# A change to a kernel

A Trainium2 kernel in raw Bass. Each change is traced through the code before it is run; then its result is given, and at the end why.

## The inputs

From the reference program:

~~~python
kernel_name = 'mk_hybrid_d1_jaxref_r8_484a71'
~~~

The reference program's inputs, by name, type and shape:

~~~text
L0_attn_a_x: float32 [4, 256, 512]
L0_attn_a_w_attn: float32 [1536, 512]
L0_attn_a_w_proj: float32 [512, 512]
L0_attn_a_adapter_wte: float32 [10, 512]
L0_attn_a_gating: float32 [1]
L0_attn_b_in_proj_w: float32 [18560, 512]
L0_attn_b_conv_w: float32 [10240, 1, 4]
L0_attn_b_conv_b: float32 [10240]
L0_attn_b_dt_bias: float32 [128]
L0_attn_b_A_log: float32 [128]
L0_attn_b_D: float32 [128]
L0_attn_b_norm_w: float32 [8192]
L0_attn_b_out_w: float32 [512, 8192]
L0_ffn_weight: float32 [512, 512]
L0_ffn_bias: float32 [512]
L0_ffn_centroids: float32 [64, 512]
L0_ffn_assignments: int32 [512]
~~~

## The kernel

This version passes the check below. Parts that the changes do not touch are left out, as marked.

~~~python
from contextlib import ExitStack
import numpy as np
import concourse.bass as bass
from concourse import mybir
F32 = mybir.dt.float32
F32R = mybir.dt.float32r
BF16 = mybir.dt.bfloat16
I32 = mybir.dt.int32
ALU = mybir.AluOpType
ACT = mybir.ActivationFunctionType
AX = mybir.AxisListType
P = 128
B, T, C = 4, 256, 512
ROWS = B * T
NT = ROWS // P
KT = C // P
EPS = 1e-5
MASKED = -1e30
HEADS, HD = 32, 16
SLOT = 32
# ... lines 21 to 23 left out
NCL = 64
THRESHOLD = 0.01
TEMPERATURE = 0.1
MH, MP, MN, MG, MK = 128, 64, 128, 8, 4
PAIRS = MH // 2 // MG
# ... lines 29 to 32 left out
def at_least(engine, semaphore, value):
    if isinstance(value, int) and value <= 0:
        return
    engine.wait_ge(semaphore, value)
# ... lines 37 to 40 left out
def layernorm_rstd(pool, t, mv, mhalf, s, base):
    pool.wait_ge(s["stat"], 2 * (base + t + 1))
    pool.tensor_scalar(mv[:, t, 1:2], mv[:, t, 1:2], EPS, None, ALU.add).then_inc(s["veps"], 1)
    pool.wait_ge(s["veps"], base + t + 1)
    pool.tensor_tensor(mv[:, t, 1:2], mv[:, t, 1:2], mhalf[:, 0:1], ALU.pow).then_inc(s["rstd"], 1)
    pool.wait_ge(s["rstd"], base + t + 1)
# ... lines 47 to 58 stand in the diff
    ln.s = {k: sh.sem(f"{tag}_{k}") for k in ("stat", "veps", "rstd", "shift", "xn", "turned", "hi", "lo")}
    def stats_dve(dve, t):
        layernorm_stats(nc, dve, sh.x, t, ln.stats, ln.mv, ln.s, 0)
    def rstd_pool(pool, t):
        layernorm_rstd(pool, t, ln.mv, sh.mhalf, ln.s, 0)
    def normalize_act(act, t):
        act.wait_ge(ln.s["shift"], t + 1)
        at_least(act, ln.s["turned"], t - 1)
        act.activation(ln.xn[:, t % 2, :], sh.x[:, t, :], ACT.Identity, scale=ln.mv[:, t, 1:2],
                       bias=ln.mv[:, t, 0:1]).then_inc(ln.s["xn"], 1)
    def turn_pe(pe, t):
        pe.wait_ge(ln.s["xn"], t + 1)
        at_least(pe, ln.s["lo"], t + 1 - banks)
        for k in range(KT):
            last = pe.transpose(sh.ps[:, ln.bank0 + t % banks, k * P:(k + 1) * P],
                                ln.xn[:, t % 2, k * P:(k + 1) * P], sh.ident[:, :])
        last.then_inc(ln.s["turned"], 1)
    def place(t):
        return slice((t % ln.n) * P, (t % ln.n + 1) * P)
    def psum(t):
        return sh.ps[:, ln.bank0 + t % banks, :].rearrange("p (k c) -> p k c", k=KT)
    def hi_act(act, t):
        act.wait_ge(ln.s["turned"], t + 1)
        act.copy(ln.hi[:, :, place(t)], psum(t)).then_inc(ln.s["hi"], 1)
    def lo_dve(dve, t):
        dve.wait_ge(ln.s["hi"], t + 1)
        dve.tensor_tensor(ln.lo[:, :, place(t)], psum(t), ln.hi[:, :, place(t)].bitcast(F32),
                          ALU.subtract).then_inc(ln.s["lo"], 1)
    ln.stats_dve, ln.rstd_pool, ln.normalize_act = stats_dve, rstd_pool, normalize_act
    ln.turn_pe, ln.hi_act, ln.lo_dve, ln.place = turn_pe, hi_act, lo_dve, place
    return ln
def three_pass(pe, out, lhs, rhs, tiles=KT):
    for k in range(tiles):
        (lh, ll), (rh, rl) = lhs(k), rhs(k)
        pe.matmul(out, lh, rh, start=(k == 0), stop=False)
        pe.matmul(out, lh, rl, start=False, stop=False)
        last = pe.matmul(out, ll, rh, start=False, stop=(k == tiles - 1))
    return last
def build_attention(nc, sh, ins):
    with ExitStack() as ctx:
        def sb(name, shape, dt=F32):
            return ctx.enter_context(nc.sbuf_tensor("att_" + name, shape, dt))
        sem = lambda name: sh.sem("att_" + name)
        ps, x = sh.ps, sh.x
# ... lines 103 to 115 left out
        def isb(name, shape, dt=F32):
            return inner.enter_context(nc.sbuf_tensor("att_" + name, shape, dt))
        with inner:
# ... lines 119 to 121 left out
            NRAW = 4
            wq_raw = isb("w_raw", [P, NRAW, C])
            wq_hi, wq_lo = isb("w_hi", [P, 3, KT, C], F32R), isb("w_lo", [P, 3, KT, C], F32R)
            cos, sin = isb("cos", [P, 2, HD]), isb("sin", [P, 2, HD])
            rows = isb("rows", [P, 2, 2, HEADS, SLOT])
# ... lines 127 to 132 left out
            made, misc = sem("made"), sem("misc_in")
            pool_padded, dve_padded = sem("pool_padded"), sem("dve_padded")
            w_hi_done, w_lo_pool, w_lo_dve = sem("w_hi_done"), sem("w_lo_pool"), sem("w_lo_dve")
            pre_done = sem("pre_done")
            proj, roped, rope_added, v_done = sem("proj"), sem("roped"), sem("rope_added"), sem("v_done")
            turned, turn_out = sem("turned"), sem("turn_out")
# ... lines 139 to 473 left out
        w_raw = sb("wp_raw", [P, 2, C])
        w_hi, w_lo = sb("wp_hi", [P, KT, C], F32R), sb("wp_lo", [P, KT, C], F32R)
# ... lines 476 to 486 left out
        aux, aux_free = sem("aux_filled"), sem("aux_free")
# ... lines 488 to 509 left out
        first_use, n_aux = {}, 0
# ... lines 511 to 619 left out
        def _(pe):
# ... lines 621 to 642 left out
            def run(stage, t):
# ... lines 644 to 656 left out
                for part in range(uses[stage]):
# ... lines 658 to 684 left out
                    last.then_inc(aux, 1)
            run("m_turn", 0)
            run("m_turn", 1)
            for i in range(n_steps):
# ... lines 689 to 692 left out
                    run(*job)
                if 0 <= i - LAG < NI:
# ... lines 695 to 873 stand in the diff
RAW = 3
WCOLS = len(CONVS) * (MK + 1) + PAIRS
AUX = ([("out", 0, i) for i in range(2)] + [("cb", b) for b in range(B)] + [("out", 0, i) for i in (2, 3)]
# ... lines 877 to 879 left out
def stream_order():
    tile = {"g": lambda g, k: g * PAIRS + k, "x": lambda g, k: NXT + g * PAIRS + k,
            "b": lambda g, k: 2 * NXT + g, "c": lambda g, k: 2 * NXT + MG + g}
    order = [2 * NXT + 2 * MG, tile["b"](0, 0), tile["c"](0, 0), tile["x"](0, 0), tile["g"](0, 0)]
    for g in range(MG):
        for kind, k in NEXT:
            gg, kk = (g + 1, 0) if kind in "bc" or k == PAIRS else (g, k)
# ... lines 887 to 893 stand in the diff
        sem = lambda name: sh.sem("mix_" + name)
        ps, x = sh.ps, sh.x
        w_stream, wo_stream = ins["w_in_stream"], ins["w_out_T"]
        cum_rows = nc.dram_tensor("cum_rows", (MH, ROWS), F32, kind="Internal").ap()
        xnT_hi = sb("xnT_hi", [P, KT, ROWS], F32R)
        xnT_lo = sb("xnT_lo", [P, KT, ROWS], F32R)
        consts = sb("consts", [P, MG, WCOLS])
        lead_w = sb("lead_w", [P, 3 * (MK + 1)])
        norm_w = sb("norm_w", [P, MG, PAIRS])
# ... lines 903 to 909 stand in the diff
            if n == 3:
                pool.wait_ge(projected, 2)
            pool.wait_ge(w_arrived[n % RAW], 16)
            raw = w_raw[:, n % RAW, :].rearrange("p (k c) -> p k c", c=P)
            pool.tensor_copy(w_hi[:, n % 2, :, :], raw).then_inc(w_hi_done, 1)
            pool.wait_ge(w_hi_done, n)
            pool.tensor_tensor(w_lo[:, n % 2, :, :], raw, w_hi[:, n % 2, :, :].bitcast(F32), ALU.subtract)\
                .then_inc(w_lo_done, 1)
        with ExitStack() as inner:
            def isb(name, shape, dt=F32):
                return inner.enter_context(nc.sbuf_tensor("mdt_" + name, shape, dt))
# ... lines 921 to 925 left out
            made, w_in, c_in, w_done = sem("dt_made"), sem("dt_w_in"), sem("dt_c_in"), sem("dt_w_done")
            proj, step, ex, moved = sem("dt_proj"), sem("dt_step"), sem("dt_exp"), sem("dt_moved")
            turned = sem("dt_turned")
# ... lines 929 to 931 left out
            def _(sp):
# ... lines 933 to 976 left out
            def _(dve):
# ... lines 978 to 1006 left out
                for n in range(4):
                    dve.wait_ge(turned, n + 1)
                    dst, scale = ((dt_rows, 1.0), (ncum_rows, -1.0))[n // 2]
# ... lines 1010 to 1012 left out
            def _(pe):
# ... lines 1014 to 1016 left out
                for half in range(2):
                    pe.wait_ge(ln.s["lo"], 4 * half + 4)
                    cols = slice(half * 512, (half + 1) * 512)
                    three_pass(pe, ps[:, half, :], lambda k: (wd_hi[:, k, :], wd_lo[:, k, :]),
                               lambda k: (xnT_hi[:, k, cols], xnT_lo[:, k, cols])).then_inc(proj, 1)
                pe.wait_ge(ex, 5)
                for n in (1, 2):
                    pe.wait_ge(w_lo_done, n)
                    for half in range(2):
                        cols = slice(half * 512, (half + 1) * 512)
                        three_pass(pe, ps[:, 2 * n - 2 + half, :],
                                   lambda k: (w_hi[:, n % 2, k, :], w_lo[:, n % 2, k, :]),
                                   lambda k: (xnT_hi[:, k, cols], xnT_lo[:, k, cols])).then_inc(projected, 1)
                for n in range(4):
                    pe.wait_ge(step, STEPS)
                    src = (dt, cum)[n // 2]
                    for j in range(4):
                        t = 4 * (n % 2) + j
                        last = pe.transpose(ps[:, 4 + n, j * P:(j + 1) * P], src[:, t * P:(t + 1) * P],
                                            sh.ident[:, :])
                    last.then_inc(turned, 1)
        wo_raw = sb("wo_raw", [P, 2, C])
        wo_hi, wo_lo = sb("wo_hi", [P, 4, C], F32R), sb("wo_lo", [P, 4, C], F32R)
# ... lines 1040 to 1046 stand in the diff
        xT = sb("xT", [P, 2, ROWS])
        x_dt = sb("x_dt", [P, NT, P])
        gated = sb("gated", [P, 2, ROWS])
        g_hi, g_lo = sb("g_hi", [P, 4, ROWS], F32R), sb("g_lo", [P, 4, ROWS], F32R)
        square = sb("square", [P, ROWS])
# ... lines 1052 to 1055 left out
        u = sb("u", [P, NT, C])
        wo_arrived = [sem(f"wo_arrived{n}") for n in range(2)]
# ... lines 1058 to 1063 stand in the diff
        aux, aux_free, u_read = sem("aux"), sem("aux_free"), sem("u_read")
# ... lines 1065 to 1070 stand in the diff
        def n_conv(g, item):
            return LEAD - 2 + len(CONVS) * g + CONVS.index(item)
        def n_gate(g, k):
            return 1 + PAIRS * g + k - 1
        def bank_of(item):
            return 2 * (NEXT.index(item) % 2)
# ... lines 1077 to 1082 stand in the diff
            return LEAD_AUX + len(AUX_FIRST) - len(AUX) + len(AUX) * g + AUX.index(use)
        TAIL = n_aux(MG, AUX[0]) - 2
        def slots_free(g, k):
            k0 = k - k % 2
            return n_aux(g, ("out", k0 - 1, 3)) + 1 if k0 else n_aux(g, AUX[0]) - 2
# ... lines 1088 to 1100 left out
        def _(sp):
            def load_w(n, at):
                at_least(sp, w_lo_done, n - RAW)
                sp.dma_start(w_raw[:, at % RAW, :], w_stream[bass.ds(n, 1), :, :]).then_inc(w_arrived[at % RAW], 16)
# ... lines 1105 to 1108 left out
            def load_spread(g, k, a):
                head = GHEADS * g + 2 * k + a
                at_least(sp, exped, head - 1)
                row = cum_rows[bass.ds(head, 1), :].broadcast_to([P, ROWS]).rearrange("p (b t) -> p b t", t=T)
                sp.dma_start(spread[:, a, :, 0:T], row).then_inc(spread_in[a], 16)
                sp.dma_start(spread[:, a, :, T:BLK], row[:, :, P:T]).then_inc(spread_in[a], 16)
            def body(g, first, last):
# ... lines 1116 to 1118 left out
                    load_spread(g, 0, 1)
                w = ahead(last)
# ... lines 1121 to 1126 stand in the diff
                        load_wo(g, k + 1)
                        load_spread(g, k + 1, 0)
                    for dg, j in mine[1:]:
                        load_w(LEAD + len(NEXT) * (g + dg) + j, LEAD + j)
                    if more:
                        load_spread(g, k + 1, 1)
                for dg, j in w[2 * PAIRS:]:
                    load_w(LEAD + len(NEXT) * (g + dg) + j, LEAD + j)
# ... lines 1135 to 1140 stand in the diff
                if not (isinstance(n, int) and n < 3):
                    pool.wait_ge(projected, 2 * (n - 2))
                pool.wait_ge(w_arrived[at % RAW], 16 * uses)
                raw = w_raw[:, at % RAW, :].rearrange("p (k c) -> p k c", c=P)
                one = ones1[:, 0:1].unsqueeze(2).broadcast_to([P, KT, P])
                pool.tensor_tensor(w_hi[:, at % 2, :, :], raw, one, ALU.mult).then_inc(w_hi_done, 1)
                pool.wait_ge(w_hi_done, n)
                pool.tensor_tensor(w_lo[:, at % 2, :, :], raw, w_hi[:, at % 2, :, :].bitcast(F32),
                                   ALU.subtract).then_inc(w_lo_done, 1)
# ... lines 1150 to 1153 left out
            def wo_low(g, k):
                pool.wait_ge(wo_hi_done, PAIRS * g + k + 1)
                pool.tensor_tensor(wo_lo[:, k % 4, :], wo_raw[:, k % 2, :], wo_hi[:, k % 4, :].bitcast(F32),
                                   ALU.subtract).then_inc(wo_lo_done, 1)
            def gate_pair(g, k):
                pair = PAIRS * g + k
                for half in range(2):
                    cols = slice(half * 512, (half + 1) * 512)
# ... lines 1162 to 1165 left out
                for half in range(2):
                    cols = slice(half * 512, (half + 1) * 512)
# ... lines 1168 to 1184 left out
            def body(g, first, last):
# ... lines 1186 to 1190 left out
                for k in range(PAIRS):
# ... lines 1192 to 1205 left out
                        causal(g, k + 1, 0)
                    for dg, j in mine[1:]:
# ... lines 1208 to 1213 stand in the diff
                for dg, j in w[2 * PAIRS:]:
                    split_ahead(g, dg, j)
            pool.memset(ones1[:, :], 1.0).then_inc(ones_made, 1)
            pool.wait_ge(ones_made, 1)
            for n in range(4, LEAD + 2):
                split_w(n, n, raw_uses(n))
# ... lines 1220 to 1225 stand in the diff
                act.wait_ge(projected, 2 * (n_prod - 1) + half + 1)
                act.activation(dst[:, half * 512:(half + 1) * 512], ps[:, bank + half, :], ACT.Identity,
                               scale=w, bias=bias).then_inc(tapped, 1)
# ... lines 1229 to 1231 left out
            def silu_gate(n_prod, dst):
                for half in range(2):
                    act.wait_ge(projected, 2 * (n_prod - 1) + half + 1)
                    act.activation(dst[:, half * 512:(half + 1) * 512], ps[:, 2 + half, :], ACT.Silu).then_inc(silu_g, 1)
# ... lines 1236 to 1238 left out
            def exps(g, k, a, batches):
# ... lines 1240 to 1243 left out
                for b in batches:
                    act.activation(decay[:, a, b, 0:T], spread[:, a, b, 0:T], ACT.Exp,
                                   bias=cur_ncum[:, 2 * b, hc:hc + 1])
                    last = act.activation(decay[:, a, b, T:BLK], spread[:, a, b, T:BLK], ACT.Exp,
                                          bias=cur_ncum[:, 2 * b + 1, hc:hc + 1])
# ... lines 1249 to 1275 left out
            def load_exp():
                act.activation(table[:, :], ones1[:, :], ACT.Exp)
            def body(g, first, last):
                act.wait_ge(cur_ready, g + 1)
                for k in range(PAIRS):
                    has_next = not (last and k == PAIRS - 1)
                    buf = (k + 1) % 2
                    if has_next:
                        w, bias = cur_conv(("x", k + 1))
# ... lines 1285 to 1299 left out
                    if has_next:
                        silu_conv(n_conv(g, ("x", k + 1)), xT[:, buf, :])
                        if not (first and k == 0):
                            act.wait_ge(squared, PAIRS * g + k)
                            act.wait_ge(g_lo_done, 2 * (PAIRS * g + k))
# ... lines 1305 to 1310 stand in the diff
                        w, bias = cur_conv((kind, 0))
                        for half in range(2):
                            tap0(n_product(g, (kind, 0)), dst, w, bias, half, bank_of((kind, 0)))
                    for kind, dst in (("b", bT), ("c", cT)):
# ... lines 1315 to 1321 left out
            for n, dst in ((1, bT[:, :]), (2, cT[:, :]), (3, xT[:, 0, :])):
                silu_conv(n - 1, dst)
# ... lines 1324 to 1329 stand in the diff
                dve.wait_ge(tapped, 2 * n_cv + half + 1)
                d = dst[:, half * 512:(half + 1) * 512].rearrange("p (b t) -> p b t", t=T)
                src = ps[:, bank + half, :].rearrange("p (b t) -> p b t", t=T)
                for shift in range(1, MK):
# ... lines 1334 to 1336 left out
                    dve.scalar_tensor_tensor(out=d[:, :, shift:T], in0=src[:, :, 0:T - shift],
                                             scalar=w[:, MK - 1 - shift:MK - shift], in1=d[:, :, shift:T],
                                             op0=ALU.mult, op1=ALU.add).then_inc(convolved, 1)
            def scale_x(before, first_head):
                for half in range(2):
                    dve.wait_ge(aux, before + half + 1)
                    dtb = dt_rows[:, 4 * half:4 * half + 4, bass.ds(first_head, 2)]
                    dve.tensor_tensor(x_dt[:, 4 * half:4 * half + 4, :].rearrange("p t (h c) -> p t h c", c=MP),
                                      aux_bank(half).rearrange("p (t h c) -> p t h c", t=4, c=MP),
                                      dtb.unsqueeze(3).broadcast_to([P, 4, 2, MP]), ALU.mult).then_inc(aux_free, 1)
# ... lines 1347 to 1356 left out
                    dve.tensor_copy(cb[:, b, :], aux_of(("cb", b))[:, 0:BLK]).then_inc(aux_free, 1)
            def take_out(before, i, t, fresh):
                dve.wait_ge(aux, before + i + 1)
                if fresh:
                    dve.tensor_copy(u[:, t, :], aux_bank(i)).then_inc(aux_free, 1)
                else:
                    dve.tensor_tensor(u[:, t, :], u[:, t, :], aux_bank(i), ALU.add).then_inc(aux_free, 1)
# ... lines 1364 to 1375 left out
            def add_row(t):
                return dve.scalar_tensor_tensor(out=x[:, t, :], in0=u[:, t, :], scalar=rstd[:, t:t + 1],
                                                in1=x[:, t, :], op0=ALU.mult, op1=ALU.add)
# ... lines 1379 to 1384 left out
            def body(g, first, last):
# ... lines 1386 to 1393 left out
                for k in range(PAIRS):
# ... lines 1395 to 1420 left out
                    for half in range(2):
                        dve.wait_ge(y_done, 2 * pair + half + 1)
                        cols = slice(half * 512, (half + 1) * 512)
                        dve.scalar_tensor_tensor(out=xT[:, k % 2, cols], in0=xT[:, k % 2, cols],
                                                 scalar=cur[:, d_col:d_col + 1], in1=ps[:, 4 + half, :],
                                                 op0=ALU.mult, op1=ALU.add).then_inc(y_skip, 1)
# ... lines 1427 to 1435 left out
            scale_x(0, 0)
            over_groups(dve, body)
# ... lines 1438 to 1451 stand in the diff
            def product(n, at, reader):
                pe.wait_ge(w_lo_done, n)
                kind, count = readers.pop(0)
                readers.append(reader)
                for half in range(2):
                    if kind == "conv":
                        pe.wait_ge(convolved, 6 * count + 3 * half + 3)
                    else:
                        pe.wait_ge(silu_g, 2 * count + half + 1)
                    cols = slice(half * 512, (half + 1) * 512)
                    three_pass(pe, ps[:, 2 * ((at + 1) % 2) + half, :],
                               lambda k: (w_hi[:, at % 2, k, :], w_lo[:, at % 2, k, :]),
                               lambda k: (xnT_hi[:, k, cols], xnT_lo[:, k, cols])).then_inc(projected, 1)
# ... lines 1465 to 1476 left out
            def out_rows(uses, pairs, s0, t, wait):
# ... lines 1478 to 1481 left out
                cols = slice(t * P, (t + 1) * P)
# ... lines 1483 to 1560 left out
            over_groups(pe, body)
            for t in range(NT):
# ... lines 1563 to 1568 stand in the diff
        sh.enter = ctx.enter_context
        sh.held = []
        def sem(name):
            sh.held.append(nc.alloc_semaphore(name=name))
            return sh.held[-1]
        sh.sem = sem
        sb = lambda name, shape, dt=F32: ctx.enter_context(nc.sbuf_tensor(name, shape, dt))
        sh.ps = ctx.enter_context(nc.psum_tensor("ps", [P, 8, 512], F32))
        sh.x = sb("x", [P, NT, C])
        sh.ident, sh.ident16 = sb("ident", [P, P]), sb("ident16", [P, P], BF16)
        sh.zeros = sb("zeros", [P, P], BF16)
# ... lines 1580 to 1591 stand in the diff
    angle = np.concatenate([angle, angle], axis=-1)
    place = lambda a: np.ascontiguousarray(a.astype(np.float32).reshape(2, P, HD).transpose(1, 0, 2))
    return place(np.cos(angle)), place(np.sin(angle))
def mixer_arrays(a):
    tiles = a["L0_attn_b_in_proj_w"].reshape(-1, P, KT, P).transpose(0, 3, 2, 1)
    taps = a["L0_attn_b_conv_w"].reshape(-1, P, MK)
    bias = a["L0_attn_b_conv_b"].reshape(-1, P)
# ... lines 1599 to 1637 left out
    ins, given = {}, {}
# ... lines 1639 to 1641 left out
        ins[name] = nc.dram_tensor("in_" + name, v.shape, mybir.dt.from_np(v.dtype), kind="ExternalInput").ap()
# ... lines 1643 to 1646 left out
~~~

## The check

Each version is built for the chip and then run in the instruction-level simulator with its race detector on. The run must end, and the outputs must be finite and agree with the reference within bounds. A version can fail by a data race, a semaphore race, a deadlock, NaN or inf, wrong values, a read of memory that it has not written, or a refusal by the build. The simulator fills memory that was never written with NaN and refuses most reads of bytes that still belong to an earlier tile.

## Change 1, to the kernel above

~~~diff
--- before.py
+++ after.py
@@ -47,12 +47,14 @@
     pool.tensor_scalar(mv[:, t, 0:1], mv[:, t, 0:1], mv[:, t, 1:2], -1.0, ALU.mult, ALU.mult).then_inc(s["shift"], 1)
 class Shared:
     pass
-def build_layernorm(nc, sh, ctx, tag, bank0, n=NT, into=None, banks=2):
+def build_layernorm(nc, sh, ctx, tag, bank0, n=NT, into=None, banks=2, xn=None):
     ln = Shared()
     ln.n = n
     ln.stats = ctx.enter_context(nc.sbuf_tensor(tag + "_stats", [P, NT, 6], F32))
     ln.mv = ctx.enter_context(nc.sbuf_tensor(tag + "_mv", [P, NT, 2], F32))
-    ln.xn = ctx.enter_context(nc.sbuf_tensor(tag + "_xn", [P, 2, C], F32))
+    ln.xn = xn
+    if xn is None:
+        ln.xn = ctx.enter_context(nc.sbuf_tensor(tag + "_xn", [P, 2, C], F32))
     ln.hi, ln.lo = into or [ctx.enter_context(nc.sbuf_tensor(tag + name, [P, KT, n * P], F32R))
                             for name in ("_xnT_hi", "_xnT_lo")]
     ln.bank0 = bank0
@@ -695,179 +697,210 @@
                     values(i - LAG)
                 for job in jobs[1:]:
                     run(*job)
-def build_ffn(nc, sh, ins, tag, out=None):
+SOFT = 8
+def ffn_parts(nc, sh, ctx, tag, m, ln, logit_bank, dense_banks):
+    f = Shared()
+    ps, x = sh.ps, sh.x
+    sem = lambda name: sh.sem(f"{tag}_{name}")
+    f.w_in, f.w_hi_done, f.w_lo_done = sem("w_in"), sem("w_hi_done"), sem("w_lo_done")
+    logits, sm, ex, best_T = sem("logits"), sem("softmax"), sem("exp"), sem("best_T")
+    mask_ps, masked = sem("mask_ps"), sem("masked")
+    dense, dense_read, summed = sem("dense"), sem("dense_read"), sem("summed")
+    bias_hit_ready, f.x_done = sem("bias_hit_ready"), sem("x_done")
+    LAST = 2 * SOFT + 2
+    def half_of(h):
+        return slice(4 * h, 4 * h + 4)
+    def logits_of(h):
+        return ps[:, logit_bank, 4 * h * NCL:4 * (h + 1) * NCL].rearrange("p (t c) -> p t c", c=NCL)
+    def w_high(act, k):
+        act.wait_ge(f.w_in, 16)
+        act.copy(m.w_hi[:, k, :], m.w_raw[:, k, :]).then_inc(f.w_hi_done, 1)
+    def w_low(engine, k):
+        engine.wait_ge(f.w_hi_done, k + 1)
+        engine.tensor_tensor(m.w_lo[:, k, :], m.w_raw[:, k, :], m.w_hi[:, k, :].bitcast(F32), ALU.subtract)\
+              .then_inc(f.w_lo_done, 1)
+    def row_logits(pe, t):
+        pe.wait_ge(ln.s["lo"], t + 1)
+        three_pass(pe, ps[:, logit_bank, t * NCL:(t + 1) * NCL],
+                   lambda k: (ln.hi[:, k, ln.place(t)], ln.lo[:, k, ln.place(t)]),
+                   lambda k: (sh.c_hi[:, k, :], sh.c_lo[:, k, :])).then_inc(logits, 1)
+    def dense_rows(pe, t):
+        if t == 0:
+            pe.wait_ge(f.w_lo_done, KT)
+        at_least(pe, dense_read, t - len(dense_banks) + 1)
+        three_pass(pe, ps[:, dense_banks[t % len(dense_banks)], :],
+                   lambda k: (ln.hi[:, k, ln.place(t)], ln.lo[:, k, ln.place(t)]),
+                   lambda k: (m.w_hi[:, k, :], m.w_lo[:, k, :])).then_inc(dense, 1)
+    def turn_best(pe, h):
+        pe.wait_ge(sm, SOFT * h + 6)
+        pe.transpose(ps[0:NCL, ln.bank0, h * P:(h + 1) * P], m.best[:, h, :], sh.ident[:, :]).then_inc(best_T, 1)
+    def spread_mask(pe):
+        pe.wait_ge(sm, LAST)
+        pe.matmul(ps[:, ln.bank0 + 1, :], m.chosen, sh.one_hot[:, :], start=True, stop=True).then_inc(mask_ps, 1)
+    def exp_half(act, h):
+        act.wait_ge(sm, SOFT * h + 2)
+        act.activation(m.prob[:, half_of(h), :], m.prob[:, half_of(h), :], ACT.Exp, scale=1.0 / TEMPERATURE)\
+           .then_inc(ex, 1)
+    def bias_rows(act, t):
+        if t == 0:
+            act.wait_ge(masked, 2)
+        at_least(act, summed, t - 1)
+        act.activation(m.bias_hit[:, t % 2, :], m.bias_m, ACT.Identity, scale=m.row[:, 3, t:t + 1])\
+           .then_inc(bias_hit_ready, 1)
+    def add_bias(pool, t):
+        pool.wait_ge(bias_hit_ready, t + 1)
+        pool.tensor_tensor(x[:, t, :], x[:, t, :], m.bias_hit[:, t % 2, :], ALU.add).then_inc(summed, 1)
+    def centre_half(dve, h):
+        rows = half_of(h)
+        dve.wait_ge(logits, 4 * h + 4)
+        dve.tensor_reduce(m.row[:, 0, rows], logits_of(h), AX.X, ALU.max).then_inc(sm, 1)
+        dve.wait_ge(sm, SOFT * h + 1)
+        dve.tensor_tensor(m.prob[:, rows, :], logits_of(h),
+                          m.row[:, 0, rows].unsqueeze(2).broadcast_to([P, 4, NCL]), ALU.subtract).then_inc(sm, 1)
+    def best_half(dve, h):
+        rows, prob = half_of(h), m.prob[:, half_of(h), :]
+        dve.wait_ge(ex, h + 1)
+        dve.tensor_reduce(m.row[:, 1, rows], prob, AX.X, ALU.add).then_inc(sm, 1)
+        dve.wait_ge(sm, SOFT * h + 3)
+        dve.reciprocal(m.row[:, 2, rows], m.row[:, 1, rows]).then_inc(sm, 1)
+        dve.wait_ge(sm, SOFT * h + 4)
+        dve.tensor_tensor(prob, prob, m.row[:, 2, rows].unsqueeze(2).broadcast_to([P, 4, NCL]), ALU.mult)\
+           .then_inc(sm, 1)
+        dve.wait_ge(sm, SOFT * h + 5)
+        dve.tensor_reduce(m.best[:, h, :], prob.rearrange("p t c -> p c t"), AX.X, ALU.max).then_inc(sm, 1)
+        dve.tensor_reduce(m.row[:, 0, rows], prob, AX.X, ALU.max).then_inc(sm, 1)
+        dve.wait_ge(sm, SOFT * h + 7)
+        dve.tensor_scalar(m.row[:, 3, rows], m.row[:, 0, rows], THRESHOLD, None, ALU.is_gt).then_inc(sm, 1)
+    def cluster_mask(dve):
+        dve.wait_ge(best_T, 2)
+        dve.tensor_reduce(m.best_c, ps[0:NCL, ln.bank0, 0:2 * P], AX.X, ALU.max).then_inc(sm, 1)
+        dve.wait_ge(sm, LAST - 1)
+        dve.tensor_scalar(m.chosen, sh.zeros[0:NCL, :], m.best_c[:, 0:1], THRESHOLD, ALU.add, ALU.is_gt)\
+           .then_inc(sm, 1)
+        dve.wait_ge(mask_ps, 1)
+        dve.tensor_copy(m.mask, ps[:, ln.bank0 + 1, :]).then_inc(masked, 1)
+        dve.wait_ge(masked, 1)
+        dve.tensor_tensor(m.bias_m, m.mask, sh.bias[:, :], ALU.mult).then_inc(masked, 1)
+        dve.wait_ge(masked, 2)
+    def add_dense(dve, t):
+        dve.wait_ge(dense, t + 1)
+        dve.scalar_tensor_tensor(out=m.part[:, t % 2, :], in0=ps[:, dense_banks[t % len(dense_banks)], :],
+                                 scalar=m.row[:, 3, t:t + 1], in1=m.mask, op0=ALU.mult, op1=ALU.mult)\
+           .then_inc(dense_read, 1)
+        dve.wait_ge(dense_read, t + 1)
+        dve.wait_ge(summed, t + 1)
+        dve.tensor_tensor(x[:, t, :], x[:, t, :], m.part[:, t % 2, :], ALU.add).then_inc(f.x_done, 1)
+    def rows_pe(pe, before_logits, before_mask):
+        ln.turn_pe(pe, 0)
+        for t in range(NT):
+            if t + 1 < NT:
+                ln.turn_pe(pe, t + 1)
+            if t == 0:
+                before_logits()
+            row_logits(pe, t)
+        dense_rows(pe, 0)
+        turn_best(pe, 0)
+        dense_rows(pe, 1)
+        turn_best(pe, 1)
+        dense_rows(pe, 2)
+        before_mask()
+        spread_mask(pe)
+        for t in range(3, NT):
+            dense_rows(pe, t)
+    def rows_dve(dve, row_of_x, before_mask):
+        for t in range(3):
+            row_of_x(t)
+            ln.stats_dve(dve, t)
+        for t in range(NT):
+            if t + 3 < NT:
+                row_of_x(t + 3)
+                ln.stats_dve(dve, t + 3)
+            ln.lo_dve(dve, t)
+            if t == 5:
+                centre_half(dve, 0)
+            if t == 6:
+                best_half(dve, 0)
+        centre_half(dve, 1)
+        best_half(dve, 1)
+        before_mask()
+        cluster_mask(dve)
+        for t in range(NT):
+            add_dense(dve, t)
+    def rows_act(act, between):
+        ln.normalize_act(act, 0)
+        for t in range(NT):
+            if t + 1 < NT:
+                ln.normalize_act(act, t + 1)
+            ln.hi_act(act, t)
+            if t == 6:
+                exp_half(act, 0)
+            between(t)
+        exp_half(act, 1)
+        for t in range(NT):
+            bias_rows(act, t)
+    f.w_high, f.w_low, f.add_bias = w_high, w_low, add_bias
+    f.rows_pe, f.rows_dve, f.rows_act = rows_pe, rows_dve, rows_act
+    return f
+def build_ffn(nc, sh, ins):
     with ExitStack() as ctx:
         def sb(name, shape, dt=F32):
-            return ctx.enter_context(nc.sbuf_tensor(f"{tag}_{name}", shape, dt))
-        sem = lambda name: sh.sem(f"{tag}_{name}")
-        ps, x = sh.ps, sh.x
-        ln = build_layernorm(nc, sh, ctx, tag + "_ln", 6)
-        w_raw = sb("w_raw", [P, KT, C])
-        w_hi, w_lo = sb("w_hi", [P, KT, C], F32R), sb("w_lo", [P, KT, C], F32R)
-        c_raw = sb("c_raw", [P, KT, P])
-        c_hi, c_lo = sb("c_hi", [P, KT, P], F32R), sb("c_lo", [P, KT, P], F32R)
-        bias = sb("bias", [P, C])
+            return ctx.enter_context(nc.sbuf_tensor("ffn1_" + name, shape, dt))
+        sem = lambda name: sh.sem("ffn1_" + name)
+        m = Shared()
+        m.w_raw, m.w_hi, m.w_lo = sb("w_raw", [P, KT, C]), sb("w_hi", [P, KT, C], F32R), sb("w_lo", [P, KT, C], F32R)
+        m.prob, m.row, m.best = sb("prob", [P, NT, NCL]), sb("row", [P, 4, NT]), sb("best", [P, 2, NCL])
+        m.best_c, m.chosen = sb("best_c", [NCL, 1])[:, :], sb("chosen", [NCL, P], BF16)[:, :]
+        m.mask, m.bias_m = sb("mask", [P, C])[:, :], sb("bias_m", [P, C])[:, :]
+        m.part, m.bias_hit = sb("part", [P, 2, C]), sb("bias_hit", [P, 2, C])
+        c_raw = sb("c_raw", [P, KT, NCL])
         assigned, assigned_f = sb("assigned", [NCL, C], I32), sb("assigned_f", [NCL, C])
         cluster_id = sb("cluster_id", [NCL, 1])
-        one_hot = sb("one_hot", [NCL, C], BF16)
-        logits_T = sb("logits_T", [NCL, ROWS])
-        prob = sb("prob", [P, NT, NCL])
-        row = sb("row", [P, 4, NT])
-        best = sb("best", [P, NCL])
-        best_c = sb("best_c", [NCL, 1])
-        chosen = sb("chosen", [NCL, P], BF16)
-        mask, bias_m = sb("mask", [P, C]), sb("bias_m", [P, C])
-        part, bias_hit = sb("part", [P, 2, C]), sb("bias_hit", [P, 2, C])
-        w_in, c_in, misc = sem("w_in"), sem("c_in"), sem("misc_in")
-        made, w_hi_done, w_lo_done, c_done = sem("made"), sem("w_hi_done"), sem("w_lo_done"), sem("c_done")
-        hot, logits, logits_out, turned = sem("hot"), sem("logits"), sem("logits_out"), sem("turned")
-        sm, ex, best_T, mask_ps, masked = sem("sm"), sem("exp"), sem("best_T"), sem("mask_ps"), sem("masked")
-        dense, dense_read, summed = sem("dense"), sem("dense_read"), sem("summed")
-        bias_hit_ready, x_done, stored = sem("bias_hit_ready"), sem("x_done"), sem("stored")
-        BANKS = [3, 4, 5, 0, 1]
+        c_in, misc, made, c_done, hot = sem("c_in"), sem("misc_in"), sem("made"), sem("c_done"), sem("hot")
+        ln = build_layernorm(nc, sh, ctx, "ffn1_ln", 6)
+        f = ffn_parts(nc, sh, ctx, "ffn1", m, ln, 2, (3, 4, 5, 0, 1))
         block = ctx.enter_context(nc.Block())
         @block.sync
         def _(sp):
-            sp.wait_ge(made, 1)
-            sp.dma_start(c_raw[:, :, 0:NCL], ins["centroids_T"]).then_inc(c_in, 16)
-            sp.dma_start(w_raw[:, :, :], ins["w_ffn_T"].rearrange("(k p) n -> p k n", p=P)).then_inc(w_in, 16)
+            sp.dma_start(c_raw[:, :, :], ins["centroids_T"]).then_inc(c_in, 16)
+            sp.dma_start(m.w_raw[:, :, :], ins["w_ffn_T"].rearrange("(k p) n -> p k n", p=P)).then_inc(f.w_in, 16)
             sp.dma_start(assigned[:, :], ins["assignments"].partition_broadcast(NCL)).then_inc(misc, 16)
-            sp.dma_start(bias[:, :], ins["ffn_bias"].partition_broadcast(P)).then_inc(misc, 16)
-            if out is not None:
-                for t in range(NT):
-                    sp.wait_ge(x_done, t + 1)
-                    sp.dma_start(out[t * P:(t + 1) * P, :], x[:, t, :]).then_inc(stored, 16)
-                sp.wait_ge(stored, 16 * NT)
+            sp.dma_start(sh.bias[:, :], ins["ffn_bias"].partition_broadcast(P)).then_inc(misc, 16)
         @block.gpsimd
         def _(pool):
-            pool.memset(c_raw[:, :, :], 0.0).then_inc(made, 1)
             pool.iota(cluster_id[:, :], pattern=[[0, 1]], base=0, channel_multiplier=1,
                       allow_small_or_imprecise_dtypes=True).then_inc(made, 1)
-            for t in range(4):
+            for t in range(3):
                 ln.rstd_pool(pool, t)
             pool.wait_ge(c_done, 1)
-            pool.tensor_tensor(c_lo[:, :, :], c_raw[:, :, :], c_hi[:, :, :].bitcast(F32), ALU.subtract)\
+            pool.tensor_tensor(sh.c_lo[:, :, :], c_raw[:, :, :], sh.c_hi[:, :, :].bitcast(F32), ALU.subtract)\
                 .then_inc(c_done, 1)
-            for t in range(4, NT):
+            for t in range(3, NT):
                 ln.rstd_pool(pool, t)
+            pool.wait_ge(misc, 32)
+            pool.wait_ge(made, 1)
+            pool.tensor_copy(assigned_f[:, :], assigned[:, :]).then_inc(hot, 1)
             for k in range(KT):
-                pool.wait_ge(w_hi_done, k + 1)
-                pool.tensor_tensor(w_lo[:, k, :], w_raw[:, k, :], w_hi[:, k, :].bitcast(F32), ALU.subtract)\
-                    .then_inc(w_lo_done, 1)
+                f.w_low(pool, k)
+            pool.wait_ge(hot, 1)
+            pool.tensor_scalar(sh.one_hot[:, :], assigned_f[:, :], cluster_id[:, 0:1], None, ALU.is_equal)\
+                .then_inc(hot, 1)
             for t in range(NT):
-                pool.wait_ge(bias_hit_ready, t + 1)
-                pool.tensor_tensor(x[:, t, :], x[:, t, :], bias_hit[:, t % 2, :], ALU.add).then_inc(summed, 1)
+                f.add_bias(pool, t)
         @block.scalar
         def _(act):
-            ln.normalize_act(act, 0)
-            for t in range(NT):
-                if t + 1 < NT:
-                    ln.normalize_act(act, t + 1)
-                ln.hi_act(act, t)
-                if t == 1:
+            def between(t):
+                if t == 0:
                     act.wait_ge(c_in, 16)
-                    act.copy(c_hi[:, :, :], c_raw[:, :, :]).then_inc(c_done, 1)
+                    act.copy(sh.c_hi[:, :, :], c_raw[:, :, :]).then_inc(c_done, 1)
                 if t >= NT - KT:
-                    act.wait_ge(w_in, 16)
-                    act.copy(w_hi[:, t - NT + KT, :], w_raw[:, t - NT + KT, :]).then_inc(w_hi_done, 1)
-            for half in range(2):
-                act.wait_ge(logits, half + 1)
-                act.copy(logits_T[:, half * 512:(half + 1) * 512], ps[0:NCL, half, :]).then_inc(logits_out, 1)
-            act.wait_ge(sm, 2)
-            act.activation(prob[:, :, :], prob[:, :, :], ACT.Exp, scale=1.0 / TEMPERATURE).then_inc(ex, 1)
-            act.wait_ge(masked, 2)
-            for t in range(NT):
-                at_least(act, summed, t - 1)
-                act.activation(bias_hit[:, t % 2, :], bias_m[:, :], ACT.Identity, scale=row[:, 3, t:t + 1])\
-                    .then_inc(bias_hit_ready, 1)
+                    f.w_high(act, t - NT + KT)
+            f.rows_act(act, between)
         @block.vector
         def _(dve):
-            for t in range(3):
-                ln.stats_dve(dve, t)
-            for t in range(NT):
-                if t + 3 < NT:
-                    ln.stats_dve(dve, t + 3)
-                ln.lo_dve(dve, t)
-            dve.wait_ge(misc, 32)
-            dve.wait_ge(made, 2)
-            dve.tensor_copy(assigned_f[:, :], assigned[:, :]).then_inc(hot, 1)
-            dve.wait_ge(hot, 1)
-            dve.tensor_scalar(one_hot[:, :], assigned_f[:, :], cluster_id[:, 0:1], None, ALU.is_equal)\
-                .then_inc(hot, 1)
-            lg = ps[:, 2, :].rearrange("p (t c) -> p t c", c=NCL)
-            def wide(a):
-                return a.unsqueeze(2).broadcast_to([P, NT, NCL])
-            dve.wait_ge(turned, 1)
-            dve.tensor_reduce(row[:, 0, :], lg, AX.X, ALU.max).then_inc(sm, 1)
-            dve.wait_ge(sm, 1)
-            dve.tensor_tensor(prob[:, :, :], lg, wide(row[:, 0, :]), ALU.subtract).then_inc(sm, 1)
-            dve.wait_ge(ex, 1)
-            dve.tensor_reduce(row[:, 1, :], prob[:, :, :], AX.X, ALU.add).then_inc(sm, 1)
-            dve.wait_ge(sm, 3)
-            dve.reciprocal(row[:, 2, :], row[:, 1, :]).then_inc(sm, 1)
-            dve.wait_ge(sm, 4)
-            dve.tensor_tensor(prob[:, :, :], prob[:, :, :], wide(row[:, 2, :]), ALU.mult).then_inc(sm, 1)
-            dve.wait_ge(sm, 5)
-            dve.tensor_reduce(best[:, :], prob[:, :, :].rearrange("p t c -> p c t"), AX.X, ALU.max).then_inc(sm, 1)
-            dve.tensor_reduce(row[:, 0, :], prob[:, :, :], AX.X, ALU.max).then_inc(sm, 1)
-            dve.wait_ge(sm, 7)
-            dve.tensor_scalar(row[:, 3, :], row[:, 0, :], THRESHOLD, None, ALU.is_gt).then_inc(sm, 1)
-            dve.wait_ge(best_T, 1)
-            dve.tensor_reduce(best_c[:, :], ps[0:NCL, 6, 0:P], AX.X, ALU.max).then_inc(sm, 1)
-            dve.wait_ge(sm, 9)
-            dve.tensor_scalar(chosen[:, :], sh.zeros[0:NCL, :], best_c[:, 0:1], THRESHOLD, ALU.add, ALU.is_gt)\
-                .then_inc(sm, 1)
-            dve.wait_ge(mask_ps, 1)
-            dve.tensor_copy(mask[:, :], ps[:, 7, :]).then_inc(masked, 1)
-            dve.wait_ge(masked, 1)
-            dve.tensor_tensor(bias_m[:, :], mask[:, :], bias[:, :], ALU.mult).then_inc(masked, 1)
-            dve.wait_ge(masked, 2)
-            for t in range(NT):
-                hit = row[:, 3, t:t + 1]
-                dve.wait_ge(dense, t + 1)
-                dve.scalar_tensor_tensor(out=part[:, t % 2, :], in0=ps[:, BANKS[t % 5], :], scalar=hit,
-                                         in1=mask[:, :], op0=ALU.mult, op1=ALU.mult).then_inc(dense_read, 1)
-                dve.wait_ge(dense_read, t + 1)
-                dve.wait_ge(summed, t + 1)
-                dve.tensor_tensor(x[:, t, :], x[:, t, :], part[:, t % 2, :], ALU.add).then_inc(x_done, 1)
+            f.rows_dve(dve, lambda t: None, lambda: dve.wait_ge(misc, 32))
         @block.tensor
         def _(pe):
-            def cluster_logits(half):
-                pe.wait_ge(ln.s["lo"], 4 * half + 4)
-                if half == 0:
-                    pe.wait_ge(c_done, 2)
-                cols = slice(half * 512, (half + 1) * 512)
-                three_pass(pe, ps[:, half, :], lambda k: (c_hi[:, k, :], c_lo[:, k, :]),
-                           lambda k: (ln.hi[:, k, cols], ln.lo[:, k, cols])).then_inc(logits, 1)
-            def dense_rows(t):
-                if t == 0:
-                    pe.wait_ge(w_lo_done, KT)
-                if t == 3:
-                    pe.wait_ge(logits_out, 2)
-                at_least(pe, dense_read, t - 4)
-                three_pass(pe, ps[:, BANKS[t % 5], :],
-                           lambda k: (ln.hi[:, k, t * P:(t + 1) * P], ln.lo[:, k, t * P:(t + 1) * P]),
-                           lambda k: (w_hi[:, k, :], w_lo[:, k, :])).then_inc(dense, 1)
-            for t in range(NT):
-                ln.turn_pe(pe, t)
-                if t == 5:
-                    cluster_logits(0)
-            cluster_logits(1)
-            pe.wait_ge(logits_out, 2)
-            for t in range(NT):
-                last = pe.transpose(ps[:, 2, t * NCL:(t + 1) * NCL], logits_T[:, t * P:(t + 1) * P],
-                                    sh.ident[0:NCL, 0:NCL])
-            last.then_inc(turned, 1)
-            for t in range(3):
-                dense_rows(t)
-            pe.wait_ge(sm, 6)
-            pe.transpose(ps[0:NCL, 6, 0:P], best[:, :], sh.ident[:, :]).then_inc(best_T, 1)
-            dense_rows(3)
-            pe.wait_ge(sm, 10)
-            pe.wait_ge(hot, 2)
-            pe.matmul(ps[:, 7, :], chosen[:, :], one_hot[:, :], start=True, stop=True).then_inc(mask_ps, 1)
-            for t in range(4, NT):
-                dense_rows(t)
+            f.rows_pe(pe, lambda: pe.wait_ge(c_done, 2), lambda: pe.wait_ge(hot, 2))
 LEAD = 5
 NEXT = [(kind, k) for k in range(1, PAIRS + 1) for kind in "xg"] + [("b", 0), ("c", 0)]
 CONVS = [it for it in NEXT if it[0] != "g"]
@@ -887,7 +920,7 @@
             if gg < MG:
                 order.append(tile[kind](gg, kk))
     return order
-def build_mixer(nc, sh, ins):
+def build_mixer(nc, sh, ins, out):
     with ExitStack() as ctx:
         def sb(name, shape, dt=F32):
             return ctx.enter_context(nc.sbuf_tensor("mix_" + name, shape, dt))
@@ -903,7 +936,8 @@
         dt_rows = sb("dt_rows", [P, NT, MH])
         ncum_rows = sb("ncum_rows", [P, NT, MH])
         w_raw = sb("w_raw", [P, RAW, KT * P])
-        w_hi, w_lo = sb("w_hi", [P, 2, KT, P], F32R), sb("w_lo", [P, 2, KT, P], F32R)
+        w_split = sb("w_split", [P, 2, 2, KT, P], F32R)
+        w_hi, w_lo = w_split[:, 0], w_split[:, 1]
         w_arrived, projected = [sem(f"w_arrived{n}") for n in range(RAW)], sem("projected")
         w_hi_done, w_lo_done = sem("w_hi_done"), sem("w_lo_done")
         def lead_split(pool, n):
@@ -1040,7 +1074,8 @@
         cur = sb("cur", [P, WCOLS])
         cur_norm = sb("cur_norm", [P, PAIRS])
         cur_ncum = sb("cur_ncum", [P, NT, GHEADS])
-        bT, cT = sb("bT", [P, ROWS]), sb("cT", [P, ROWS])
+        bcT = sb("bcT", [P, 2, ROWS])
+        bT, cT = bcT[:, 0, :], bcT[:, 1, :]
         spread = sb("spread", [P, 2, B, BLK])
         cb = sb("cb", [P, B, BLK])
         decay = sb("decay", [P, 2, B, BLK])
@@ -1058,6 +1093,7 @@
         wo_scaled, wo_hi_done, wo_lo_done = sem("wo_scaled"), sem("wo_hi_done"), sem("wo_lo_done")
         spread_in = [sem(f"spread_in{a}") for a in range(2)]
         ones_made, cur_ready = sem("ones_made"), sem("cur_ready")
+        x_added, stored = sem("x_added"), sem("stored")
         tapped, convolved = sem("tapped"), sem("convolved")
         silu_x, silu_g = sem("silu_conv"), sem("silu_gate")
         exped, selected, mixed, y_done = sem("exped"), sem("selected"), sem("mixed"), sem("y_done")
@@ -1065,6 +1101,20 @@
         y_skip, y_gated, g_hi_done, g_lo_done = sem("y_skip"), sem("y_gated"), sem("g_hi_done"), sem("g_lo_done")
         squared, summed = sem("squared"), sem("squares_summed")
         rstd_done = sem("rstd_done")
+        flat = lambda ap, letters: ap.rearrange(f"p {letters} -> p ({letters})")
+        m = Shared()
+        m.w_raw = flat(bcT[:, :, :], "a t").rearrange("p (k c) -> p k c", c=C)
+        m.w_hi = flat(g_hi[:, 0:2, :], "s t").rearrange("p (k c) -> p k c", c=C)
+        m.w_lo = flat(w_split[:, :, :, :, :], "h s k c").rearrange("p (k c) -> p k c", c=C)
+        m.prob = flat(cb[:, :, :], "b c")[:, 0:NT * NCL].rearrange("p (t c) -> p t c", c=NCL)
+        m.row, m.best = sb("ffn_row", [P, 4, NT]), sb("ffn_best", [P, 2, NCL])
+        m.best_c, m.chosen = sb("ffn_best_c", [NCL, 1])[:, :], sb("ffn_chosen", [NCL, P], BF16)[:, :]
+        m.mask, m.bias_m = gated[:, 0, 0:C], gated[:, 0, C:2 * C]
+        m.part = gated[:, 1, :].rearrange("p (s c) -> p s c", c=C)
+        m.bias_hit = xT[:, 0, :].rearrange("p (s c) -> p s c", c=C)
+        ln = build_layernorm(nc, sh, ctx, "ffn2_ln", 0, into=(xnT_hi, xnT_lo),
+                             xn=square[:, :].rearrange("p (s c) -> p s c", c=C))
+        f = ffn_parts(nc, sh, ctx, "ffn2", m, ln, 2, (3, 4, 5, 6, 7))
         block = ctx.enter_context(nc.Block())
         def n_product(g, item):
             return LEAD + len(NEXT) * g + NEXT.index(item)
@@ -1077,6 +1127,7 @@
         def items(last):
             return NEXT[:2 * (PAIRS - 1)] if last else NEXT
         LEAD_AUX = 2
+        N_PRODUCTS = LEAD + len(NEXT) * (MG - 1) + len(items(True))
         def n_aux(g, use):
             if isinstance(g, int) and g == 0:
                 return LEAD_AUX + AUX_FIRST.index(use)
@@ -1121,6 +1172,9 @@
                 for k in range(PAIRS):
                     more = not (last and k == PAIRS - 1)
                     mine = w[2 * k:2 * k + 2]
+                    if last and k == 4:
+                        sp.wait_ge(aux, n_aux(g, ("cb", B - 1)) + 1)
+                        sp.dma_start(m.w_raw, ins["w_ffn_T"].rearrange("(k p) n -> p k n", p=P)).then_inc(f.w_in, 16)
                     for dg, j in mine[:1]:
                         load_w(LEAD + len(NEXT) * (g + dg) + j, LEAD + j)
                     if more:
@@ -1135,6 +1189,10 @@
             for n in range(RAW + 1, LEAD + 2):
                 load_w(n, n)
             over_groups(sp, body)
+            for t in range(NT):
+                sp.wait_ge(f.x_done, t + 1)
+                sp.dma_start(out[t * P:(t + 1) * P, :], x[:, t, :]).then_inc(stored, 16)
+            sp.wait_ge(stored, 16 * NT)
         @block.gpsimd
         def _(pool):
             def split_w(n, at, uses):
@@ -1208,6 +1266,10 @@
                         split_ahead(g, dg, j)
                     if more:
                         pool.wait_ge(spread_in[1], 32 * (PAIRS * g + k + 2))
+                    else:
+                        pool.wait_ge(projected, 2 * (N_PRODUCTS - 1))
+                        for j in range(KT):
+                            f.w_low(pool, j)
                     gate_pair(g, k)
                     if more:
                         causal(g, k + 1, 1)
@@ -1220,6 +1282,10 @@
             over_groups(pool, body)
             add_square(MG - 1, PAIRS - 1)
             group_rstd(MG - 1, TAIL + 4 + 2)
+            for t in range(NT):
+                ln.rstd_pool(pool, t)
+            for t in range(NT):
+                f.add_bias(pool, t)
         @block.scalar
         def _(act):
             def tap0(n_prod, dst, w, bias, half, bank=0):
@@ -1305,6 +1371,10 @@
                         silu_gate(n_product(g, ("g", k + 1)), gated[:, buf, :])
                     if k < PAIRS - 1:
                         load_exp()
+                    if not has_next:
+                        act.wait_ge(aux, n_aux(g, ("out", k, 3)) + 1)
+                        for j in range(KT):
+                            f.w_high(act, j)
                     high(g, k, first)
                 if not last:
                     for kind, dst in (("b", bT), ("c", cT)):
@@ -1324,6 +1394,9 @@
             silu_gate(4, gated[:, 0, :])
             over_groups(act, body)
             square_pair(MG - 1, PAIRS - 1, False)
+            load_exp()
+            act.wait_ge(summed, (PAIRS - 1) * MG)
+            f.rows_act(act, lambda t: None)
         @block.vector
         def _(dve):
             def conv_taps(n_cv, dst, w, half, bank=0):
@@ -1438,14 +1511,18 @@
             for t in range(4):
                 take_out(TAIL, t, t, False)
             variance(TAIL + 4)
-            for t in range(4, NT):
-                take_out(TAIL + 2, t, t, False)
+            def row_of_x(t):
+                if t < 3:
+                    take_out(TAIL + 2, 4 + t, 4 + t, False)
+                if t == 2:
+                    take_out(TAIL + 2, 7, 7, False)
+                if t == 0:
+                    dve.wait_ge(rstd_done, MG)
                 if t == 4:
-                    dve.wait_ge(rstd_done, MG)
-                add_row(t - 4)
-            dve.wait_ge(aux_free, TAIL + 2 + NT)
-            for t in range(4, NT):
-                add_row(t)
+                    dve.wait_ge(aux_free, TAIL + 2 + NT)
+                add_row(t).then_inc(x_added, 1)
+                dve.wait_ge(x_added, t + 1)
+            f.rows_dve(dve, row_of_x, lambda: None)
         @block.tensor
         def _(pe):
             readers = [("conv", 0), ("conv", 1)]
@@ -1563,6 +1640,9 @@
                 if t == 4:
                     sum_squares(MG - 1, TAIL + 4)
                 out_rows(TAIL + t + 2 * (t // 4), PAIRS * MG, 2, t, t % 4 == 0)
+            pe.wait_ge(silu_g, 2 * PAIRS * MG)
+            pe.wait_ge(y_skip, 2 * PAIRS * MG)
+            f.rows_pe(pe, lambda: None, lambda: None)
 def build(nc, ins, out):
     with ExitStack() as ctx:
         sh = Shared()
@@ -1580,12 +1660,18 @@
         sh.mask_qk = sb("mask_qk", [P, P], BF16)
         sh.mhalf = sb("minus_half", [P, 1])
         sh.x_arrived = [sh.sem(f"x_arrived{t}") for t in range(NT)]
-        phases = ((build_attention, ()), (build_ffn, ("ffn1",)), (build_mixer, ()), (build_ffn, ("ffn2", out)))
-        for phase, args in phases:
-            phase(nc, sh, ins, *args)
+        def end_of_phase():
             nc.clear_and_free_semaphores(sh.held)
             sh.held = []
             nc.all_engine_barrier()
+        build_attention(nc, sh, ins)
+        end_of_phase()
+        sh.c_hi, sh.c_lo = sb("c_hi", [P, KT, NCL], F32R), sb("c_lo", [P, KT, NCL], F32R)
+        sh.bias, sh.one_hot = sb("ffn_bias", [P, C]), sb("one_hot", [NCL, C], BF16)
+        build_ffn(nc, sh, ins)
+        end_of_phase()
+        build_mixer(nc, sh, ins, out)
+        end_of_phase()
 def rope_tables():
     theta = (1.0 / np.float32(10000.0) ** (np.arange(0, HD, 2, dtype=np.float32) / np.float32(HD))).astype(np.float32)
     angle = np.outer(np.arange(T, dtype=np.float32), theta).astype(np.float32)
~~~

### Trace

1. Hunks in order.
- `build_layernorm` gains `xn`.
- `ffn_parts` holds the FFN, softmax in halves, with `sm` counted by `SOFT` = 8. `build_ffn` is now ffn1 only.
- `build_mixer` gains `out`. `w_hi`/`w_lo` become views of `w_split`, and `bT`/`cT` become views of `bcT`.
- `m.*` aliases mixer buffers for ffn2: `m.w_raw`=bcT, `m.w_hi`=g_hi[0:2], `m.w_lo`=w_split, `m.prob`=cb, `m.mask`/`m.bias_m`=gated[0], `m.part`=gated[1], `m.bias_hit`=xT[0], xn=square.
- sp loads the FFN weight at last k==4. pool runs `w_low` at the last pair, act runs `w_high`, dve interleaves `add_row` with statistics, and pe appends `rows_pe`.
- `build` allocates `c_hi`, `c_lo`, `bias`, `one_hot` after attention.

2. Constants. MG=8, and PAIRS = 64//8 = 8. NEXT has 18 items. The last group has 14 items, so N_PRODUCTS = 5+126+14 = 145 counts products 0..144, product 0 being the dt product. `projected` gets 2 per product from n=1, so `2 * (n_prod - 1) + half + 1` is at most 2*143+2 = 288. `2 * (N_PRODUCTS - 1)` = 288, which means all products are done. Reachable.

3. Softmax counts. `centre_half(0)` gives 1, 2. `best_half(0)`: add 3, reciprocal 4, mult 5, best 6, row max 7, threshold 8. Half 1 gives 9..16. `cluster_mask` gives 17 and 18, and LAST=18. `turn_best(h)` waits 8h+6, the best reduce. DVE increments come from one engine. The threshold's value 8 is covered by later waits for `m.row[3]`: act waits `masked`>=2, which follows wait 17 on DVE.

4. `best_half` reads `m.row[:, 1, rows]` after wait 3, and the third `tensor_reduce` writes row 0 after its centring read completed (sm 2, implied by ex). `exp_half(1)` waits 10. On half 1, `logits_of(1)` reads logit bank 2 columns 256..511. For half 0, `logits_of(0)` reads bank 2 while PE writes rows 4..7 into the same bank. Does DVE read bank 2 during PE's matmuls?
`centre_half(0)` is called at t==5 in `rows_dve`, after `lo_dve(5)`, and waits only `logits` >= 4. PE's `row_logits(4)` needs only `lo`>=5, already true, and `row_logits(5)` needs `lo`>=6. PE writes ps[:, 2, 256:320] or the next 64 columns while DVE reads ps[:, 2, 0:256]. PE waits on no `sm` there, and DVE does not wait `logits` >= 6.

5. Is that pair reported? The Trainium skill's PSUM page says a TensorE write and a VectorE read of one bank and quadrant at once raises a collision even at disjoint columns. The check names PSUM bank conflicts among races. Is there an indirect ordering? `lo_dve(5)` increments `lo` to 6, and that alone admits `row_logits(5)`, once PE has issued `turn_pe(6)`. `turn_pe(6)` waits `xn`>=7 and `lo` >= 5, and `xn` 7 depends on `shift` 7, statistics for t=6, issued in DVE's iteration t=3. So none of PE's waits for `row_logits(5)` depends on `centre_half(0)`. DVE then issues `centre_half(0)` directly after `lo_dve(5)`. `row_logits(5)` writes bank 2 on all 128 partitions, and `centre_half` reads it on 128 partitions. The accesses are unordered in both directions.

6. Does `row_logits` with start also clear bits in bank 2? Each t group is closed before the next opens, so nothing accumulating is damaged. Data of finished columns stays.

7. The `m.w_raw` load. At last k==4, sp waits `n_aux(g, ("cb", 3)) + 1`. cb products on PE read bT and cT. AUX is partly hidden. x_dt and cb belong to the group start, and the last group makes no new b/c (`if not last`). The write follows the reads PE completed. Act wrote bT before the cb products.

8. `f.w_high` writes g_hi[0:2], slots of pairs 0 and 1 mod 4. `high(7)` uses slot 3. Slots 0 and 1 held pairs 4 and 5, whose out rows were consumed at ("out", 7, 3) if that use covers pairs up to 5 or so; `slots_free(g, k)` waits ("out", k0-1, 3) for k0=6, so ("out", 5, 3) frees pairs before it. Use ("out", 7, 3) is at odd k and precedes TAIL. Out uses for pairs 6, 7 come in TAIL with slots 2, 3. If ("out", 7, 3) covers pairs 4 and 5, slots 0 and 1 are free. `m.w_hi` needs KT*C = 2048 = 2*1024 elements, which matches.

9. `m.w_lo` writes w_split after projected 288, so every product's read of w_hi/w_lo is done. Size is 2*2*4*128 = 2048, contiguous.
`m.w_hi` producer waits `w_in`>=16 with one load. In pool, `w_low` sits before `gate_pair(7)`, while act issues `w_high` after ("out", 7, 3) before `high(7)`. Does PE's ("out", 7, 3) need pool's `gate_pair(7)`? Act's `high(7)` needs the gate, but act waits first on out uses that concern earlier pairs. No cycle appears in the printed lines.

10. gated[0] is `m.mask`: the last readers of gated parity 0 are those of pair 6, in pool and act. `gated[:, 1]` is pair 7's gate. xT[0] as bias_hit: pair 6. square as xn: act waits `summed` >= (PAIRS-1)*MG = 56. `square_pair` of the last pair also writes square, read by pool's `add_square(7,7)`. Which hidden line increments `summed`, and over which pairs, is left out. The normalisation additionally depends on `shift`, which pool issues after `add_square` and `group_rstd`, so pool's reads come first. PE's sum of the accumulated tile is ahead of rstd.

11. PE tail. Banks 0, 1 take layernorm transposes after waits on `silu_g` and `y_skip`. Bank 2, 3 prior readers: silu_g 128 covers gates. Aux banks 6, 7 and the tail out rows: `dense_rows` bank 6 comes after `m.mask` work and all take_out. In ffn1 banks (3,4,5,0,1) are free, with `at_least(pe, dense_read, t - 4)`.

12. `rows_dve` order. `row_of_x(0)` takes 4, `row_of_x(1)` takes 5, `row_of_x(2)` takes 6 and 7. The aux wait is before+i+1 for i = 4..7, as in the old loop. `aux_free` reaches TAIL+2+8 before t=4, unchanged. `rstd_done` MG precedes `add_row(0)`.

13. Deadlock check in ffn1: pool issues rstd 0..2, then `c_done`>=1 by act after `hi_act(0)`; PE's `before_logits` waits `c_done` 2 after `turn_pe(1)`. `hi_act(0)` needs `turned` 1 only. Pool's `w_low` waits `w_hi_done`, from act at t=4..7; dense on PE comes later. `exp_half(0)` at act t==6 waits sm 2 after DVE t==5, which needs `logits` 4. `row_logits(3)` needs `turn_pe(4)`, already fed. Live.

14. Weighing. The one uncovered pair is bank 2: `centre_half(0)` reads it while `row_logits(5)` (and possibly 4 and 6) writes it. It exists in ffn1 before the mixer runs, and no semaphore orders it. A detector that works by exact bytes would miss it, since the columns are disjoint; one that works by bank catches it at ffn1. The aliasing in the mixer looks closed by its waits, apart from lines left out. The forecast is a data race on PSUM bank 2.

Verdict before the run: it fails with a data race (chance of passing: 36 in 100).

### Result

The version failed with a data race.

~~~text
PsumBankConflict: PSUM bank conflict (core 0): DVE READ(ps) and the earlier PE WRITE(ps) both use PSUM bank 2, partitions 0-31, and nothing orders them: the earlier instruction is PE instruction #1788 and engine DVE is only synchronized with PE instructions through #1776.
Prior Instruction I-3675 :  PE Matmult out=[dt.float32@ps_set+1280:[[4096, 128], [1, 64]]] in=[dt.float32r@c_hi_set+192:[[256, 128], [1, 64]], dt.float32r@ffn1_ln_xnT_lo_set+3584:[[4096, 128], [1, 128]]] start_tensor_calc=False stop_tensor_calc=True tile_size=(128, 128) tile_position=(0, 0)  update:S[ffn1_logits]++1
Current Instruction I-3491 : DVE TensorReduce wait:S[ffn1_logits]>=4 out=[dt.float32@ffn1_row_set:[[32, 128], [1, 4]]] in=[dt.float32@ps_set+1024:[[4096, 128], [64, 4], [1, 64]]] op=AluOpType.max axis=AxisListType.X  update:S[ffn1_softmax]++1
~~~

## Trying a fix

Steps 4 and 5 found this. The message's PE write at 1280 is 2 * 512 + 256, so `row_logits(4)`; #1776, twelve matmuls before #1788, ends `row_logits(3)`. PE needs `sm` >= 2 before row 4, covering both bank reads in `centre_half(0)` in both FFNs.

~~~diff
--- before.py
+++ after.py
@@ -722,4 +722,6 @@
     def row_logits(pe, t):
         pe.wait_ge(ln.s["lo"], t + 1)
+        if t == 4:
+            pe.wait_ge(sm, 2)
         three_pass(pe, ps[:, logit_bank, t * NCL:(t + 1) * NCL],
                    lambda k: (ln.hi[:, k, ln.place(t)], ln.lo[:, k, ln.place(t)]),
~~~

Rows 4 to 7 now follow both reads of half 0. No cycle appears: `centre_half(0)` follows `lo_dve(5)`, whose `turn_pe(5)` is issued before `row_logits(4)`, and it needs only four logits. `exp_half(0)` needs `turn_pe(6)`, which comes after the wait is satisfied. Half 1 already waits for all eight rows. The main risk is a fault in the mixer's aliased buffers, likely ordered but resting on left-out lines. Chance of passing: 77 in 100.

The patched version passed the check.

The pass confirms that ordering row 4 behind `centre_half(0)` removes the conflict; it was not run on a chip. It cures the fault and keeps the halves, giving up any overlap of rows 4 and 5 with that step. The try's "ends `row_logits(3)`" is false: `turn_pe(5)` is issued between the two rows, so #1776 is its last transpose. Both FFNs share the mended line.

## Why change 1 failed

The deciding rule is in the Trainium skill's PSUM page: two engines may not use one bank and quadrant at once, even at disjoint columns.

Before the change, DVE's first read of the logits waited for `turned`, raised by the last of all eight transposes into bank 2. No dense tile used that bank, so PE had no further write to it.

A chip is exposed too: where the accesses overlap, the PSUM page gives `PSUM_COLLISION` and mostly wrong data for the reader. How often they would overlap is not run.

The trace in hindsight. The forecast was right. Steps 4 and 5 decided it: they set `logits` >= 4 against later tiles in bank 2. Step 5 argued the pair through `row_logits(5)`; the reported write is `row_logits(4)`, which step 4 had already named as columns 256:320, so the cause is the same.

Some phrases are false. Step 5 says that the check names PSUM bank conflicts among races; the printed check lists "a data race" and "a semaphore race" and names no PSUM bank. Step 11 says that the dense rows of bank 6 come after the `m.mask` work; in ffn2 `dense_rows(3)` is queued behind `spread_mask`, which waits `sm` 18 and so follows every `take_out`, but no wait holds it for the copy into `m.mask`. Step 14 says "(and possibly 4 and 6)". Tile 4 is certain to be unordered, and it is the pair reported. Tile 6 is ordered: it needs `lo` >= 7, from `lo_dve(6)`, which DVE issues behind `centre_half(0)` in its strict FIFO. Step 7 puts `x_dt` at the group start, but `scale_x` fills it for two heads, by `bass.ds(first_head, 2)`, and a group has eight such pairs, so it is refilled through the group; the load it discusses writes `bcT`, so nothing there turns on this.

The result settles that for these two engines' accesses to PSUM the detector goes by bank, not by exact bytes. Steps 7 to 10 rested partly on left-out lines. The failure came in ffn1, so it said nothing of the mixer aliases; the patched version ran through the mixer and ffn2 with no fault reported.

To carry over. When work on a whole PSUM result is split so that it starts on the first half, check whether another engine can still read or write the same bank and quadrant, as TensorE does here with the second half; disjoint columns and a wait for the first half's matmuls do not separate the two engines.
